# A change to a kernel

A Trainium2 kernel in raw Bass. Each change is traced through the code before it is run; then its result is given, and at the end why.

## The inputs

The reference program's inputs, by name, type and shape:

~~~text
x: float32 [64, 64, 256]
ctx_1024: float32 [64, 256, 256]
mask_Bx1x1xS2_bk0: bool [64, 1, 1, 256]
L0_xattn_Wq: float32 [256, 256]
L0_xattn_Wk: float32 [256, 256]
L0_xattn_Wv: float32 [256, 256]
L0_xattn_Wo: float32 [256, 256]
L0_xattn_rel_bias: float32 [16, 32]
L0_attn_norm_g: float32 [256]
L0_attn_norm_b: float32 [256]
L0_attn_Wq: float32 [256, 1024]
L0_attn_Wkv: float32 [256, 2048]
L0_attn_q_scale: float32 [64]
L0_attn_k_scale: float32 [64]
L0_attn_null_kv: float32 [16, 4, 64]
L0_attn_Wout: float32 [1024, 256]
L0_ffn_wi: float32 [1024, 256]
L0_ffn_bi: float32 [1024]
L0_ffn_wo: float32 [256, 1024]
L0_ffn_bo: float32 [256]
L0_ffn_lora_A: float32 [8, 16, 256]
L0_ffn_lora_B: float32 [8, 1024, 16]
L0_ffn_gate_w: float32 [8, 256]
L0_ffn_gate_b: float32 [8]
~~~

## The kernel

This version passes the check below. Parts that the changes do not touch are left out, as marked.

~~~python
from contextlib import ExitStack
import numpy as np
import concourse.bass as bass
from concourse import mybir
F32, F16 = mybir.dt.float32, mybir.dt.float16
I32, U8 = mybir.dt.int32, mybir.dt.uint8
ALU = mybir.AluOpType
ACT = mybir.ActivationFunctionType
AX = mybir.AxisListType.X
P = 128
B, TQ, TK, D = 64, 64, 256, 256
BU = P // TQ
UNITS = B // BU
KD = D // P
XH, XD = 16, D // 16
XPAIRS = XH // 2
XTILES = BU * XPAIRS
NBUCKET, DIAGS = 32, TQ + TK
AH, AD, NNULL = 16, 64, 2
INNER = AH * AD
AK = TQ + NNULL
APAIRS = AH // 2
FF, E, R = 1024, 8, 16
FC = FF // P
BIAS_ROWS = 36
# ... lines 26 to 30 left out
UP, DOWN = 2.0 ** 8, 2.0 ** -8
TURN_LAG = 3
PV_LAG = 2
QUAD = 4
S_BUFS, PT_BUFS = TURN_LAG + 1, 2 * QUAD
SLOTS = range(-14, 43)
SLOT = dict(
# ... lines 38 to 44 left out
    act_x_split_ctx=(14,), act_x_copy_inv=(39,), act_x_copy_weights=(42,),
    act_x_exp=(1, 1, 3, 3, 3, 11, 12, 12, 12, 19, 22, 24, 27, 27, 27, 28),
    act_x_copy_probs=(3, 3, 3, 11, 12, 12, 12, 14, 21, 22, 28, 28, 28, 31, 42, 42), act_x_merge=(42,),
    act_f_copy_turned=(-3,), act_f_exp=(-2,), act_f_copy_z=(1,), act_f_relu=(3, 22), act_f_split_hid=(23, 27),
# ... lines 49 to 61 stand in the diff
)
PER_UNIT = dict(
    x_loaded=16, ctx_loaded=16, mask_loaded=16, out_stored=16,
# ... lines 65 to 71 stand in the diff
    av_done=2, aq_copied=2, ak_copied=2, av_copied=4, a_squared=4, a_sumsq=2, a_len=4, a_unit=2,
    aq_turned=2, aq_spread=2, ak_turned=2, ak_placed=2, as_done=2, as_biased=4, a_soft=10,
    a_exp=2, ap_turned=4, ap_copied=4, apv_done=2, apv_hi=2, apv_copied=2, ao_done=1, x2_ready=1,
    f_kept=1, f_stats=2, f_rstd=2, f_normed=1, f_turned=1, f_turned_copied=2, z_done=1,
    z_copied=1, f_exp=1, route=9, z_routed=3, z_turned=1, z_turned_copied=2,
# ... lines 77 to 83 stand in the diff
    bucket = (r > 0) * 16 + np.where(np.abs(r) < 8, np.abs(r), far)
    onehot = (bucket[None, :] == np.arange(NBUCKET)[:, None]).astype(np.float32)
    start = 2.0 ** (-2.0 ** (-(np.log2(AH) - 3)))
    slopes = np.array([start * start ** i for i in range(AH)], dtype=np.float32)
    q = np.arange(TQ)[:, None]
    col = np.concatenate([NNULL + np.arange(TQ), np.arange(NNULL)])[None, :]
    dist = -np.abs(col - (q + NNULL)).astype(np.float32)
    alibi = slopes[None, :, None] * dist[:, None, :]
    alibi = np.where((col > q + NNULL)[:, None, :], np.float32(-MASKED), alibi)
    alibi = np.tile(alibi, (BU, 1, 1)).astype(np.float32)
# ... lines 94 to 103 stand in the diff
                c_pick=pick, c_lower=lower)
def build(nc, io, out):
    with ExitStack() as ctx:
        def sb(name, shape, dt=F32):
            return ctx.enter_context(nc.sbuf_tensor(name, shape, dt))
        def bank(name):
            return ctx.enter_context(nc.psum_tensor(name, [P, 512], F32))
        sem = {n: ctx.enter_context(nc.semaphore(n)) for n in (*PER_UNIT, *ONCE)}
        def at(name, u, k):
            return u * PER_UNIT[name] + k
        def seen(u):
            return not isinstance(u, int) or u >= 0
        def lone(eng, name, u, k):
            value = at(name, u, k)
            if not isinstance(value, int):
# ... lines 119 to 121 left out
        def split(name, shape):
            return sb(name, [shape[0], 2, *shape[1:]], F16)
        wq, wk, wv, wo = (split(n, [P, KD, D]) for n in ("wq", "wk", "wv", "wo"))
        a_wq, a_wk, a_wv = (split(n, [P, KD, INNER]) for n in ("a_wq", "a_wk", "a_wv"))
# ... lines 126 to 136 stand in the diff
        reltab = sb("reltab", [XH, DIAGS])
        bias = sb("bias", [P, XPAIRS, TK])
        nulls = sb("nulls", [AH * NNULL, AD])
        null_sq = sb("null_sq", [AH * NNULL, AD])
        null_len, half = sb("null_len", [AH * NNULL, 2]), sb("half", [P, 2 * AH])
        x_ld, x_res, x_n = sb("x_ld", [P, D]), sb("x_res", [P, D]), sb("x_n", [P, D])
        ctxT, mask32, negm = sb("ctxT", [P, KD, BU, TK]), sb("mask32", [32, BU * TK // 4], I32), sb("negm", [32, BU * TK], F16)
        x_st, x_mv, x_rs = sb("x_st", [P, 6]), sb("x_mv", [P, 2]), sb("x_rs", [P, 2])
        ctxS, xnT = split("ctxS", [P, KD, BU * TK]), split("xnT", [P, KD, P])
        qT, kT = split("qT", [P, KD, BU, 2, TQ]), sb("kT", [P, KD, 2, BU, TK], F16)
        v = sb("v", [P, BU * 2, D])
        qst = sb("qst", [P, XPAIRS, BU, 2 * TQ], F16)
# ... lines 149 to 155 stand in the diff
        oT = split("oT", [P, KD, BU, TQ])
        x1 = sb("x1", [P, D])
        a_res, a_x, a_n = sb("a_res", [P, D]), sb("a_x", [P, D]), sb("a_n", [P, D])
        a_st, a_mv, a_rs = sb("a_st", [P, 2, 6]), sb("a_mv", [P, 2, 2]), sb("a_rs", [P, 2, 2])
        aT = split("aT", [P, KD, P])
        a_nT, anT = sb("a_nT", [P, KD, P]), split("anT", [P, KD, P])
# ... lines 162 to 168 stand in the diff
        akT = sb("akT", [P, APAIRS, BU, AK])
        av = sb("av", [AK, BU, INNER])
        aS = sb("aS", [P, AH, AK])
        a_mx, a_sum = sb("a_mx", [P, AH]), sb("a_sum", [P, AH])
        apT, aoT = a_work[0:AK, :].rearrange("p (h t) -> p h t", h=AH), split("aoT", [P, APAIRS, P])
# ... lines 174 to 182 left out
        f_h = sb("f_h", [P, FC, P])
        hT = split("hT", [P, FC, P])
        ps_s = [bank("ps_s0"), bank("ps_s1")]
# ... lines 186 to 189 left out
        table = nc.dram_tensor("table", [XH, TQ, DIAGS], F32)
        table_ap = table.ap()
        k_hbm = nc.dram_tensor("k_hbm", [KD, 2, P, BU * TK], F16)
        q_hbm = nc.dram_tensor("q_hbm", [KD, 2, P, BU * 2 * TQ], F16)
# ... lines 194 to 196 left out
        def due(name, s):
            return [n for n, slot in enumerate(SLOT[name]) if slot == s]
        def last_user(t, bufs):
            return XTILES - 1 - (XTILES - 1 - t) % bufs
# ... lines 201 to 207 left out
        N_CONST = 16
        pieces = [("wkT", 0, D, wk), ("wvT", 0, D, wv), ("wqT", 0, D, wq), ("woT", 0, D, wo),
                  ("a_wq", 0, INNER, a_wq), ("a_wkv", 0, INNER, a_wk), ("a_wkv", INNER, INNER, a_wv),
# ... lines 211 to 221 stand in the diff
                if seen(u - 1):
                    sp.wait_ge(sem["x_normed"], lone(sp, "x_normed", u - 1, 1))
                if seen(u - 1):
                    sp.wait_ge(sem["x_kept"], lone(sp, "x_kept", u - 1, 1))
                sp.dma_start(x_ld[:], io["x"][bass.ts(u, P), :]).then_inc(sem["x_loaded"], 16)
                if seen(u - 1):
                    sp.wait_ge(sem["mask_scaled"], lone(sp, "mask_scaled", u - 1, 1))
                sp.dma_start(mask32[:], io["mask"][bass.ts(u, 1), :].broadcast_to([32, BU * TK // 4])).then_inc(sem["mask_loaded"], 16)
            def load_ctx(u):
                if seen(u - 1):
                    sp.wait_ge(sem["ctx_split"], lone(sp, "ctx_split", u - 1, 2))
                if seen(u - 1):
                    sp.wait_ge(sem["v_done"], lone(sp, "v_done", u - 1, 2))
                sp.dma_start(ctxT[:].rearrange("p c b k -> p (c b k)"),
                             io["ctxT"][bass.ts(u, P), :]).then_inc(sem["ctx_loaded"], 16)
            def stack_mask(u):
                sp.wait_ge(sem["mask_scaled"], lone(sp, "mask_scaled", u, 1))
                if seen(u - 1):
                    sp.wait_ge(sem["scores_done"], lone(sp, "scores_done", u - 1, XTILES))
                sp.dma_start(kst[MASK_ROW:P].rearrange("p n b k -> p n (b k)"),
                             negm[:].unsqueeze(1).broadcast_to([32, XPAIRS, BU * TK])).then_inc(sem["mask_stacked"], 16)
            def get(to, hbm, first, name):
                rows = to.shape[0]
                sp.dma_start(to.rearrange("p (g r) n m -> p g (r n m)", g=KD),
                             hbm.ap().rearrange("g k (r f) n -> (k r) g (f n)", f=4)[first:first + rows])\
                    .then_inc(sem[name], 16)
            def stack_k_out(u):
                if seen(u - 1):
                    sp.wait_ge(sem["k_stacked"], lone(sp, "k_stacked", u - 1, 32))
                sp.wait_ge(sem["k_copied"], lone(sp, "k_copied", u, 2))
                sp.dma_start(k_hbm.ap().rearrange("g k p n -> p (g k) n"),
                             kT[:].rearrange("p g k b n -> p (g k) (b n)")).then_inc(sem["k_out"], 16)
            def stack_q_out(u):
                if seen(u - 1):
                    sp.wait_ge(sem["q_stacked"], lone(sp, "q_stacked", u - 1, 32))
                for k, done in enumerate(("q_hi", "q_spread")):
                    sp.wait_ge(sem[done], lone(sp, done, u, 1))
                    sp.dma_start(q_hbm.ap()[:, k].rearrange("g p n -> p g n"),
                                 qT[:, k].rearrange("p g b h q -> p g (b h q)")).then_inc(sem["q_out"], 16)
            def stack_k_in(u):
                if seen(u - 1):
                    sp.wait_ge(sem["scores_done"], lone(sp, "scores_done", u - 1, XTILES))
                sp.wait_ge(sem["k_out"], lone(sp, "k_out", u, 16))
                get(kst[0:32], k_hbm, 0, "k_stacked")
                get(kst[32:96], k_hbm, 0, "k_stacked")
            def stack_q_in(u):
                if seen(u - 1):
                    sp.wait_ge(sem["scores_done"], lone(sp, "scores_done", u - 1, XTILES))
                sp.wait_ge(sem["q_out"], lone(sp, "q_out", u, 32))
                get(qst[0:64], q_hbm, 0, "q_stacked")
                get(qst[64:96], q_hbm, 0, "q_stacked")
            def const(dst, src):
                sp.dma_start(dst, src).then_inc(sem["consts"], 16)
# ... lines 275 to 304 stand in the diff
            sp.wait_ge(sem["half"], 2)
            const(f_bi[0:4, :], io["f_bi"])
            const(f_bi[32:BIAS_ROWS, :], io["f_bi"])
            const(f_chunk[:], io["c_chunk"])
            const(f_bo2[:], io["f_bo"].partition_broadcast(P))
            const(f_gb[:], io["f_gb"].partition_broadcast(P))
            const(lower[:], io["c_lower"])
            const(a_g[:], io["a_g"])
            const(a_b[:], io["a_b"])
            for h2 in range(2):
                const(a_qs[h2 * AD:(h2 + 1) * AD, :], io["a_qs"])
# ... lines 316 to 335 stand in the diff
                    sp.dma_start(out[bass.ts(u, P), :], f_out[:]).then_inc(sem["out_stored"], 16)
            steps(sp, step)
            sp.wait_ge(sem["out_stored"], 16 * UNITS)
        ALL_CONST = 16 * N_CONST
        @block.tensor
        def _(pe):
            mm, turn = nc.tensor.matmul, nc.tensor.transpose
            def mm3(to, left, right, start, stop, **flags):
                mm(to, left(0), right(0), start=start, stop=False, **flags)
                mm(to, left(0), right(1), start=False, stop=False, **flags)
                return mm(to, left(1), right(0), start=False, stop=stop, **flags)
            def setup_table():
                pe.wait_ge(sem["rel_loaded"], 32)
                mm(ps_s[0][0:XH, 0:DIAGS], relT[:], onehot[:], start=True, stop=True)\
# ... lines 350 to 357 left out
            def x_k(u, g):
                if isinstance(u, int) and u == 0:
                    pe.wait_ge(sem["split_lo"], 1)
                if g == 0:
                    pe.wait_ge(sem["ctx_split"], at("ctx_split", u, 2))
                if seen(u - 1) and g == 0:
                    pe.wait_ge(sem["biased"], at("biased", u - 1, XTILES - 1))
                if seen(u - 1) and g == 1:
                    pe.wait_ge(sem["weights_copied"], at("weights_copied", u - 1, 1))
                for c in range(KD):
                    last = mm3(ps_s[g][:], lambda k: wk[:, k, c, g * P:(g + 1) * P],
                               lambda k: ctxS[:, k, c, :], c == 0, c == KD - 1)
                last.then_inc(sem["k_done"], 1)
            def x_v(u, n):
                if isinstance(u, int) and u == 0:
                    pe.wait_ge(sem["split_lo"], 2)
                if seen(u - 1):
                    pe.wait_ge(sem["probs_copied"], at("probs_copied", u - 1, XTILES - 1 + n))
# ... lines 376 to 389 left out
            def x_q(u):
                if isinstance(u, int) and u == 0:
                    pe.wait_ge(sem["split_lo"], 3)
# ... lines 393 to 399 left out
            def x_scores(u, t):
                b, pair = t // XPAIRS, t % XPAIRS
# ... lines 402 to 406 left out
                elif t >= 2:
                    pe.wait_ge(sem["biased"], at("biased", u, t - 1))
                mm(ps_s[t % 2][:, 0:TK], qst[:, pair, b, :], kst[:, pair, b, :], start=True, stop=True)\
                    .then_inc(sem["scores_done"], 1)
            def x_turn_probs(u, t):
                pe.wait_ge(sem["exp_done"], at("exp_done", u, t + 1))
# ... lines 413 to 419 left out
            def x_pv(u, n):
                b, g = n // KD, n % KD
                pe.wait_ge(sem["probs_copied"], at("probs_copied", u, QUAD * (n + 1)))
# ... lines 423 to 426 left out
                o = ps_o[:, (g * BU + b) * P:(g * BU + b + 1) * P]
                for c in range(2):
                    for p4 in range(QUAD):
                        pair = QUAD * g + p4
                        last = mm(o[32 * p4:32 * p4 + 32, :], v[:, 2 * b + c, pair * 32:(pair + 1) * 32],
                                  pT[:, (QUAD * n + p4) % PT_BUFS, c, :], start=(c == 0), stop=(c == 1))
                last.then_inc(sem["pv_done"], 1)
            def x_turn_inv(u):
                pe.wait_ge(sem["inv_ready"], at("inv_ready", u, 1))
# ... lines 436 to 442 stand in the diff
                            n = ((g * BU + b) * 2 + h2) * TQ
                            last = mm(ps_s[1][:, n:n + TQ], pick[:, b * KD + g, h2, :],
                                      x_invT[:, h2 * TQ:(h2 + 1) * TQ], start=True, stop=True)
                last.then_inc(sem["weights_done"], 1)
# ... lines 447 to 452 left out
            def a_turn(u, n):
# ... lines 454 to 459 left out
                src = (a_x, a_n)[n]
                for c in range(KD):
                    last = turn(ps_a[0][:, (n * KD + c) * P:(n * KD + c + 1) * P],
                                src[:, c * P:(c + 1) * P], ident[:])
# ... lines 464 to 489 left out
            def a_turn_kq(u, which, n):
# ... lines 491 to 496 left out
                for j in range(4):
                    pair = 4 * n + j
                    last = turn(ps_a[1 - n][:, j * P:(j + 1) * P],
                                a_raw[:, which, 2 * pair:2 * pair + 2, :].rearrange("p h d -> p (h d)"),
# ... lines 501 to 589 left out
            pe.wait_ge(sem["first_consts"], 32)
            pe.wait_ge(sem["half"], 4)
            def step(i, do_x, do_a, do_f):
                ua, uf = i - 1, i - 2
                if isinstance(i, int) and i == 1:
                    setup_nulls()
                    pe.wait_ge(sem["split_lo"], len(pieces))
# ... lines 597 to 661 left out
        def _(act):
            go = nc.scalar.activation
            def setup_nulls():
                act.wait_ge(sem["consts"], ALL_CONST)
                act.wait_ge(sem["set_pe"], 2)
                src = ps_a[0][0:AD, 0:AH * NNULL].rearrange("d (pair h n) -> d h pair n", h=2, n=NNULL)
                for h2 in range(2):
                    for b in range(BU):
# ... lines 670 to 676 stand in the diff
                act.wait_ge(sem["ctx_loaded"], at("ctx_loaded", u, 16))
                if seen(u - 1):
                    act.wait_ge(sem["v_done"], at("v_done", u - 1, 2))
                go(ctxS[:, 0].rearrange("p c n -> p (c n)"), ctxT[:].rearrange("p c b k -> p (c b k)"),
                   ACT.Copy).then_inc(sem["ctx_split"], 1)
            def x_copy_turned(u):
                act.wait_ge(sem["x_turned"], at("x_turned", u, 1))
                go(xnT[:, 0].rearrange("p c t -> p (c t)"), ps_f[:, 0:2 * P], ACT.Copy)\
                    .then_inc(sem["x_turned_copied"], 1)
            def x_copy_k(u, g):
# ... lines 687 to 690 left out
                go(kT[:, g, 0].rearrange("p b k -> p (b k)"), ps_s[g][:], ACT.Copy, scale=DOWN)\
                    .then_inc(sem["k_hi"], 1)
            def x_spread_q(u):
# ... lines 694 to 696 left out
                q = ps_f[:, 256:512].rearrange("p (n q) -> p n q", q=TQ)
                for h2 in range(2):
                    rows = slice(h2 * 64, h2 * 64 + 64)
                    last = go(qT[rows, 0, :, :, h2].rearrange("p g b q -> p (g b) q"), q[rows], ACT.Copy, scale=DOWN)
                last.then_inc(sem["q_hi"], 1)
            def x_exp(u, t):
                act.wait_ge(sem["biased"], at("biased", u, t + 1))
                if t == 0:
                    if seen(u - 1):
                        act.wait_ge(sem["inv_ready"], at("inv_ready", u - 1, 1))
                go(S[:, t % S_BUFS, :], S[:, t % S_BUFS, :], ACT.Exp, bias=x_nmx[:, t:t + 1], scale=-1.0,
                   accum_out=x_sum[:, t:t + 1]).then_inc(sem["exp_done"], 1)
            def x_copy_probs(u, t):
                act.wait_ge(sem["probs_turned"], at("probs_turned", u, t + 1))
                if t % QUAD == 0:
                    n = t // QUAD
                    if n >= 2:
                        act.wait_ge(sem["pv_done"], at("pv_done", u, n - 1))
                    elif seen(u - 1):
                        act.wait_ge(sem["pv_done"], at("pv_done", u - 1, XTILES // QUAD - 1 + n))
                go(pT[:, t % PT_BUFS].rearrange("p c m -> p (c m)"), ps_t[t % 2][:, 0:2 * P], ACT.Copy)\
                    .then_inc(sem["probs_copied"], 1)
            def x_copy_v(u, n):
                if n == 0:
                    if seen(u - 1):
                        act.wait_ge(sem["pv_done"], at("pv_done", u - 1, XTILES // QUAD))
                act.wait_ge(sem["v_done"], at("v_done", u, n + 1))
                go(v[:, 2 * n:2 * n + 2, :].rearrange("p t d -> p (t d)"), ps_t[n][:], ACT.Copy,
# ... lines 725 to 736 stand in the diff
                    act.wait_ge(sem["xo_done"], at("xo_done", u - 1, 1))
                go(oT[:, 0].rearrange("p g b q -> p (g b) q"), o_sum.rearrange("p g b q -> p (g b) q"),
                   ACT.Copy).then_inc(sem["merged"], 1)
            def a_copy_turned(u, n):
                act.wait_ge(sem["a_turned"], at("a_turned", u, n + 1))
                if n == 0:
                    if seen(u - 1):
                        act.wait_ge(sem["av_done"], at("av_done", u - 1, 2))
                    go(aT[:, 0].rearrange("p c t -> p (c t)"), ps_a[0][:, 0:2 * P], ACT.Copy)\
                        .then_inc(sem["ax_split"], 1)
                else:
                    if seen(u - 1):
                        act.wait_ge(sem["aq_done"], at("aq_done", u - 1, 2))
                    for c in range(KD):
                        last = go(a_nT[:, c, :], ps_a[0][:, (2 + c) * P:(3 + c) * P], ACT.Identity,
                                  bias=a_b[:, c:c + 1], scale=a_g[:, c:c + 1])
                    last.then_inc(sem["a_turned_copied"], 1)
                    act.wait_ge(sem["a_turned_copied"], at("a_turned_copied", u, 1))
                    go(anT[:, 0].rearrange("p c t -> p (c t)"), a_nT[:].rearrange("p c t -> p (c t)"), ACT.Copy)\
                        .then_inc(sem["an_split"], 1)
            def a_copy_raw(u, which, n):
# ... lines 758 to 762 left out
                go(a_raw[:, which, 8 * n:8 * n + 8, :].rearrange("p h d -> p (h d)"),
                   ps_a[1 - n][:], ACT.Copy, scale=DOWN).then_inc(sem[copied], 1)
                if seen(u - 1) and n == 0:
                    act.wait_ge(sem["a_sumsq"], at("a_sumsq", u - 1, which + 1))
                go(a_sq[:, which, 8 * n:8 * n + 8, :].rearrange("p h d -> p (h d)"),
                   ps_a[1 - n][:], ACT.Square, scale=DOWN).then_inc(sem["a_squared"], 1)
            def a_copy_v(u, n):
# ... lines 770 to 773 left out
                for b in range(BU):
                    go(av[0:TQ, b, n * 512:(n + 1) * 512], ps_a[1 - n][b * TQ:(b + 1) * TQ, :],
                       ACT.Copy, scale=DOWN).then_inc(sem["av_copied"], 1)
            def a_exp(u, half):
                act.wait_ge(sem["a_soft"], at("a_soft", u, 2 * half + 2))
                s = aS[:, 8 * half:8 * half + 8, :].rearrange("p h k -> p (h k)")
                go(s, s, ACT.Exp).then_inc(sem["a_exp"], 1)
            def a_copy_probs(u, n):
# ... lines 782 to 785 left out
                go(apT[:, 4 * n:4 * n + 4, :].rearrange("k h t -> k (h t)"), ps_a[(n + 1) % 2][0:AK, :],
                   ACT.Copy).then_inc(sem["ap_copied"], 1)
            def a_copy_pv(u, n):
# ... lines 789 to 791 left out
                go(aoT[:, 0, 4 * n:4 * n + 4, :].rearrange("p c t -> p (c t)"), ps_a[1 - n][:], ACT.Copy)\
                    .then_inc(sem["apv_hi"], 1)
            def f_copy_turned(u):
# ... lines 795 to 797 left out
                go(fT[:, 0].rearrange("p c t -> p (c t)"), ps_f[:, 0:2 * P], ACT.Copy)\
                    .then_inc(sem["f_turned_copied"], 1)
            def f_exp(u):
                act.wait_ge(sem["route"], at("route", u, 2))
                go(g_e[:], g_s[:], ACT.Exp, bias=g_1[:, 0:1], accum_out=g_1[:, 1:2])\
                    .then_inc(sem["f_exp"], 1)
            def f_copy_z(u):
# ... lines 805 to 807 left out
                go(zT[:, 0].rearrange("p n t -> p (n t)"), ps_f[:, 0:2 * P], ACT.Copy)\
                    .then_inc(sem["z_turned_copied"], 1)
            def f_relu(u, n):
# ... lines 811 to 813 left out
                go(f_h[:, 4 * n:4 * n + 4, :].rearrange("p c t -> p (c t)"), ps_f[:], ACT.Relu)\
                    .then_inc(sem["relu_done"], 1)
            def f_split_hid(u, n):
# ... lines 817 to 819 left out
                go(hT[:, 0, 4 * n:4 * n + 4, :].rearrange("p c t -> p (c t)"),
                   f_h[:, 4 * n:4 * n + 4, :].rearrange("p c t -> p (c t)"), ACT.Copy, scale=DOWN)\
                    .then_inc(sem["hid_hi"], 1)
            def a_spread(u, n):
# ... lines 824 to 827 left out
                go(aqT[:, 4 * n:4 * n + 4, :].rearrange("p c t -> p (c t)"), ps_a[1 - n][:],
                   ACT.Copy, scale=a_qk[:, 0:1]).then_inc(sem["aq_spread"], 1)
            def step(i, do_x, do_a, do_f):
                ua, uf = i - 1, i - 2
                ahead = do_x and not (isinstance(i, int) and i + 1 >= UNITS)
                if isinstance(i, int) and i == 1:
                    setup_nulls()
                    act.wait_ge(sem["set_dve"], 3)
                for s in SLOTS:
                    if do_x:
                        for n in due("act_x_copy_turned", s):
                            x_copy_turned(i)
                        for n in due("act_x_copy_k", s):
                            x_copy_k(i, n)
                        for n in due("act_x_spread_q", s):
# ... lines 843 to 850 stand in the diff
                        for n in due("act_f_exp", s):
                            f_exp(uf)
                        for n in due("act_f_copy_z", s):
# ... lines 854 to 890 left out
            split_hi(0)
            x_split_ctx(0)
            for n in range(1, X_PIECES):
                split_hi(n)
            act.wait_ge(sem["half"], 4)
            steps(act, step)
        @block.vector
        def _(dve):
            tt, ts, stt = nc.vector.tensor_tensor, nc.vector.tensor_scalar, nc.vector.scalar_tensor_tensor
            def setup_table():
                dve.wait_ge(sem["set_pe"], 1)
                nc.vector.tensor_copy(reltab[:], ps_s[0][0:XH, 0:DIAGS]).then_inc(sem["set_dve"], 1)
            def setup():
                dve.wait_ge(sem["consts"], ALL_CONST)
                tt(a_qk[:], a_qs[:], a_ks[:], ALU.mult).then_inc(sem["set_dve"], 1)
                dve.wait_ge(sem["set_dve"], 2)
                ts(a_qk[:], a_qk[:], 8.0, None, ALU.mult).then_inc(sem["set_dve"], 1)
# ... lines 908 to 910 left out
                ts(f_bo2[:], f_bo2[:], 2.0, None, ALU.mult).then_inc(sem["set_dve"], 1)
                ts(f_bis[:], f_bi[:], UP, None, ALU.mult).then_inc(sem["set_dve"], 1)
                dve.wait_ge(sem["set_dve"], 6)
                stt(f_bis[32:BIAS_ROWS, :], f_bi[32:BIAS_ROWS, :], UP, f_bis[32:BIAS_ROWS, :], ALU.mult, ALU.subtract)\
                    .then_inc(sem["set_dve"], 1)
            def split_lo(n):
                dve.wait_ge(sem["split_hi"], n + 1)
                src, hi, lo = staged(n)
                stt(lo, src, UP, hi, ALU.mult, ALU.subtract).then_inc(sem["split_lo"], 1)
            def stats(u, src, st, mv, name, k):
                nc.vector.bn_stats(st, src).then_inc(sem[name], 1)
                dve.wait_ge(sem[name], lone(dve, name, u, 2 * k + 1))
                nc.vector.bn_aggr(mv, st).then_inc(sem[name], 1)
            def norm(src, dst, mv, rs):
                return ts(dst, src, mv[:, 0:1], rs[:, 1:2], ALU.subtract, ALU.mult)
# ... lines 926 to 933 left out
            def rest(to, of, less):
                return tt(to, of, less, ALU.subtract)
# ... lines 936 to 939 left out
            def x_spread_q(u):
                dve.wait_ge(sem["q_hi"], at("q_hi", u, 1))
                q = ps_f[:, 256:512].rearrange("p (n q) -> p n q", q=TQ)
                for h2 in range(2):
                    rows = slice(h2 * 64, h2 * 64 + 64)
                    hi, lo = (qT[rows, k, :, :, h2].rearrange("p g b q -> p (g b) q") for k in range(2))
                    last = stt(lo, q[rows], DOWN, hi, ALU.mult, ALU.subtract)
                last.then_inc(sem["q_spread"], 1)
            def x_split_k(u, g):
                dve.wait_ge(sem["k_hi"], at("k_hi", u, g + 1))
                hi, lo = (kT[:, g, k].rearrange("p b k -> p (b k)") for k in range(2))
# ... lines 951 to 956 stand in the diff
                elif seen(u - 1):
                    dve.wait_ge(sem["probs_turned"], lone(dve, "probs_turned", u - 1, last_user(t, S_BUFS) + 1))
                nc.vector.tensor_tensor_reduce(
                    out=S[:, t % S_BUFS, :], in0=ps_s[t % 2][:, 0:TK], in1=bias[:, pair, :], scale=-1.0,
                    scalar=BIG, op0=ALU.add, op1=ALU.min, accum_out=x_nmx[:, t:t + 1])\
                    .then_inc(sem["biased"], 1)
            def x_invert(u):
# ... lines 964 to 970 stand in the diff
                tt(o_all[:].rearrange("p g b h q -> p (g b h q)"), ps_o[:], weights[:], ALU.mult)\
                    .then_inc(sem["weighted"], 1)
                dve.wait_ge(sem["weighted"], at("weighted", u, 1))
                halves = [o_all[:, :, :, h2].rearrange("p g b q -> p (g b) q") for h2 in range(2)]
# ... lines 975 to 977 left out
            def x_residual(u):
# ... lines 979 to 984 left out
                stt(x1[:], ps_o[:, 0:D], DOWN, x_res[:], ALU.mult, ALU.add).then_inc(sem["x1_ready"], 1)
            def a_stats(u, k):
                src = (x1, a_x)[k]
# ... lines 988 to 991 left out
                stats(u, src[:], a_st[:, k], a_mv[:, k], "a_stats", k)
            def a_norm(u, k):
                src, dst = ((x1, a_x), (a_x, a_n))[k]
# ... lines 995 to 997 left out
                norm(src[:], dst[:], a_mv[:, k], a_rs[:, k]).then_inc(sem["a_normed"], 1)
# ... lines 999 to 1010 left out
            def a_unit(u, which):
                dve.wait_ge(sem["a_len"], at("a_len", u, 2 * which + 2))
                tt(a_raw[:, which], a_raw[:, which],
                   a_len[:, which, :].unsqueeze(2).broadcast_to([P, AH, AD]), ALU.mult)\
                    .then_inc(sem["a_unit"], 1)
            def a_place_keys(u, n):
# ... lines 1017 to 1020 left out
                nc.vector.tensor_copy(
                    akT[:, 4 * n:4 * n + 4, :, 0:TQ],
                    ps_a[1 - n][:].rearrange("p (j b t) -> p j b t", j=4, b=BU)).then_inc(sem["ak_placed"], 1)
            def a_bias(u, n):
                part, h2 = n // 2, n % 2
# ... lines 1026 to 1029 left out
                heads = slice(8 * part + h2, 8 * part + 8, 2)
                tt(aS[:, heads, :], ps_a[1 - h2][:, 0:4 * AK].rearrange("p (h k) -> p h k", h=4),
                   alibi[:, heads, :], ALU.add).then_inc(sem["as_biased"], 1)
            def a_softmax_top(u, part):
                h = slice(8 * part, 8 * part + 8)
                dve.wait_ge(sem["as_biased"], at("as_biased", u, 2 * part + 2))
                nc.vector.tensor_reduce(a_mx[:, h], aS[:, h, :], AX, ALU.max).then_inc(sem["a_soft"], 1)
# ... lines 1037 to 1039 left out
            def a_softmax_end(u, part):
                h = slice(8 * part, 8 * part + 8)
                dve.wait_ge(sem["a_exp"], at("a_exp", u, part + 1))
                nc.vector.tensor_reduce(a_sum[:, h], aS[:, h, :], AX, ALU.add).then_inc(sem["a_soft"], 1)
                dve.wait_ge(sem["a_soft"], at("a_soft", u, 4 + 3 * part + 1))
                nc.vector.reciprocal(a_sum[:, h], a_sum[:, h]).then_inc(sem["a_soft"], 1)
# ... lines 1046 to 1048 left out
            def a_split_pv(u, n):
                dve.wait_ge(sem["apv_hi"], at("apv_hi", u, n + 1))
                hi, lo = (aoT[:, k, 4 * n:4 * n + 4, :].rearrange("p c t -> p (c t)") for k in range(2))
                rest(lo, ps_a[1 - n][:], hi).then_inc(sem["apv_copied"], 1)
            def a_residual(u):
# ... lines 1054 to 1059 left out
                stt(x2[:], ps_a[1][:, 0:D], DOWN, a_res[:], ALU.mult, ALU.add).then_inc(sem["x2_ready"], 1)
# ... lines 1061 to 1076 left out
            def f_logits(u):
# ... lines 1078 to 1080 left out
                ts(z[:, 0:P], ps_f[:, 0:P], DOWN, None, ALU.mult).then_inc(sem["z_copied"], 1)
                stt(g_s[:], ps_f[:, P:P + E], DOWN, f_gb[:], ALU.mult, ALU.add).then_inc(sem["route"], 1)
# ... lines 1083 to 1085 left out
            def f_route(u):
                dve.wait_ge(sem["f_exp"], at("f_exp", u, 1))
                nc.vector.reciprocal(g_1[:, 2:3], g_1[:, 1:2]).then_inc(sem["route"], 1)
                dve.wait_ge(sem["route"], at("route", u, 3))
                ts(g_s[:], g_e[:], g_1[:, 2:3], None, ALU.mult).then_inc(sem["route"], 1)
                dve.wait_ge(sem["route"], at("route", u, 4))
                mine = g_s[:].unsqueeze(2).broadcast_to([P, E, E])
                other = g_s[:].unsqueeze(1).broadcast_to([P, E, E])
# ... lines 1094 to 1096 left out
                tt(g_eq[:], g_eq[:], lower[:], ALU.mult).then_inc(sem["route"], 1)
# ... lines 1098 to 1106 left out
                stt(g_top[:], g_rank[:], 2.0, g_s[:], ALU.is_lt, ALU.mult, accum_out=g_1[:, 3:4])\
# ... lines 1108 to 1112 left out
                for n in range(2):
                    tt(zr[:, n], zs, g_sel[:, n, :].unsqueeze(2).broadcast_to([P, E, R]), ALU.mult)\
                        .then_inc(sem["z_routed"], 1)
                dve.wait_ge(sem["z_routed"], at("z_routed", u, 2))
                tt(zr[:, 2], zr[:, 1], zr[:, 0], ALU.subtract).then_inc(sem["z_routed"], 1)
            def f_second(u, n):
                dve.wait_ge(sem["hid_second"], at("hid_second", u, n + 1))
                h = f_h[:, 4 * n:4 * n + 4, :].rearrange("p c t -> p (c t)")
                stt(h, ps_f[:], 0.0, h, ALU.max, ALU.add).then_inc(sem["hid_ready"], 1)
            def f_split_hid(u, n):
                dve.wait_ge(sem["hid_hi"], at("hid_hi", u, n + 1))
                c = slice(4 * n, 4 * n + 4)
                stt(hT[:, 1, c, :], f_h[:, c, :], DOWN, hT[:, 0, c, :], ALU.mult, ALU.subtract)\
                    .then_inc(sem["hid_split"], 1)
            def f_final(u):
# ... lines 1128 to 1130 left out
                stt(f_out[:], ps_f[:, 0:D], DOWN, f_bo2[:], ALU.mult, ALU.add).then_inc(sem["y_sum"], 1)
                dve.wait_ge(sem["y_sum"], at("y_sum", u, 1))
                dve.wait_ge(sem["f_kept"], at("f_kept", u, 1))
                stt(f_out[:], f_out[:], g_1[:, 3:4], f_res[:], ALU.mult, ALU.add)\
                    .then_inc(sem["out_ready"], 1)
            setup_table()
            x_stats(0)
            split_lo(0)
# ... lines 1139 to 1145 stand in the diff
                ahead = do_x and not (isinstance(i, int) and i + 1 >= UNITS)
                for s in SLOTS:
                    if do_a:
# ... lines 1149 to 1171 left out
                    if do_f:
                        for n in due("dve_f_split_turned", s):
                            f_split_turned(uf)
                        for n in due("dve_f_logits", s):
                            f_logits(uf)
                        for n in due("dve_f_route", s):
# ... lines 1178 to 1185 stand in the diff
                        for n in due("dve_a_lengths", s):
                            a_lengths(ua, n)
                        for n in due("dve_a_unit", s):
# ... lines 1189 to 1206 left out
                    if ahead:
                        for n in due("dve_x_stats", s):
                            x_stats(i + 1)
                        for n in due("dve_x_norm", s):
                            x_norm(i + 1)
                    if do_x:
                        for t in due("dve_x_bias", s):
# ... lines 1214 to 1219 stand in the diff
                    setup()
            steps(dve, step)
        @block.gpsimd
        def _(pool):
            tt, ts = nc.gpsimd.tensor_tensor, nc.gpsimd.tensor_scalar
            def setup():
                pool.memset(half[:], -0.5).then_inc(sem["half"], 1)
                pool.memset(f_bi[:], 0.0).then_inc(sem["half"], 1)
                pool.wait_ge(sem["half"], 2)
                pool.memset(qst[MASK_ROW:P], KEEP).then_inc(sem["half"], 1)
                pool.wait_ge(sem["half"], 3)
                pool.memset(qT[:], 0.0).then_inc(sem["half"], 1)
                pool.wait_ge(sem["half"], 4)
                pool.memset(x_inv[:], 0.0).then_inc(sem["half"], 1)
                pool.wait_ge(sem["half"], 5)
            def setup_nulls():
                pool.wait_ge(sem["consts"], ALL_CONST)
                tt(null_sq[:], nulls[:], nulls[:], ALU.mult).then_inc(sem["set_pool"], 1)
                pool.wait_ge(sem["set_dve"], 4)
                ts(null_len[:, 1:2], null_len[:, 0:1], 1e-24, None, ALU.max).then_inc(sem["half"], 1)
                pool.wait_ge(sem["half"], 6)
                tt(null_len[:, 1:2], null_len[:, 1:2], half[0:32, 0:1], ALU.pow).then_inc(sem["half"], 1)
                pool.wait_ge(sem["half"], 7)
                ts(nulls[:], nulls[:], null_len[:, 1:2], None, ALU.mult).then_inc(sem["set_pool"], 1)
            def rstd(u, mv, rs, stats, done, k):
# ... lines 1245 to 1247 left out
                tt(rs[:, 1:2], rs[:, 0:1], half[:, 0:1], ALU.pow).then_inc(sem[done], 1)
# ... lines 1249 to 1252 left out
            def x_split_ctx(u):
                pool.wait_ge(sem["ctx_split"], lone(pool, "ctx_split", u, 1))
                tt(ctxS[:, 1].rearrange("p c n -> p (c n)"), ctxT[:].rearrange("p c b k -> p (c b k)"),
                   ctxS[:, 0].rearrange("p c n -> p (c n)"), ALU.subtract).then_inc(sem["ctx_split"], 1)
# ... lines 1257 to 1261 left out
            def x_mask(u):
# ... lines 1263 to 1265 left out
                ts(negm[:], mask32[:].bitcast(U8), KEEP, -KEEP, ALU.mult, ALU.add).then_inc(sem["mask_scaled"], 1)
# ... lines 1267 to 1275 left out
            def a_length(u, which):
# ... lines 1277 to 1282 left out
                tt(ln, ln, half[:, 0:AH], ALU.pow).then_inc(sem["a_len"], 1)
# ... lines 1284 to 1329 left out
def kernel(**inputs):
# ... lines 1331 to 1337 left out
    arrays = dict(
# ... lines 1339 to 1349 left out
        f_bi=a["L0_ffn_bi"].reshape(2, 4, P).transpose(1, 0, 2).reshape(4, 2 * P), f_bo=a["L0_ffn_bo"], f_gb=a["L0_ffn_gate_b"],
# ... lines 1351 to 1356 left out
    io = {k: nc.dram_tensor("in_" + k, val.shape, mybir.dt.from_np(val.dtype), kind="ExternalInput").ap()
# ... lines 1358 to 1362 left out
~~~

## The check

Each version is built for the chip and then run in the instruction-level simulator with its race detector on. The run must end, and the outputs must be finite and agree with the reference within bounds. A version can fail by a data race, a semaphore race, a deadlock, NaN or inf, wrong values, a read of memory that it has not written, or a refusal by the build. The simulator fills memory that was never written with NaN and refuses most reads of bytes that still belong to an earlier tile. The race detector takes semaphore waits and drains, with what follows from them, as order. Queue order serves between TensorE's matmuls and transposes, except in the row-tile case below; on another engine it does not order a compute instruction's write after an earlier compute instruction's read, whatever the distance. It also counts as data races, when nothing orders them, two engines on one PSUM bank and 32-partition quadrant, reads included; two matmuls from different row tiles of one tiling mode into one bank and quadrant; and two Pool instructions in which different Q7 cores both read or both write the same 16 partitions, the cores being counted from each operand's start partition. A wait on an engine's compute instruction covers its earlier compute instructions. Most reads of SBUF or PSUM bytes last written under another tensor's name are refused, padding included.

## Change 1, to the kernel above

~~~diff
--- before.py
+++ after.py
@@ -49,13 +49,14 @@
     act_a_copy_turned=(-12, -3), act_a_copy_k=(-3, 0), act_a_copy_q=(0, 0), act_a_copy_v=(1, 1),
     act_a_spread=(6, 8), act_a_exp=(14, 22), act_a_copy_probs=(24, 24, 27, 27), act_a_copy_pv=(28, 28),
     dve_x_residual=(-11,), dve_x_split_turned=(-9,), dve_x_split_k=(-14, -10), dve_x_spread_q=(-6,),
-    dve_x_stats=(31,), dve_x_norm=(40,), dve_x_inv=(36,),
+    dve_x_stats=(31,), dve_x_norm=(40,), dve_x_inv=(36,), dve_x_split_inv=(39,),
     dve_x_bias=(-5, -4, -4, -3, -2, 5, 5, 5, 5, 8, 22, 26, 26, 26, 27, 28), dve_x_merge=(42,),
     dve_a_residual=(-8,), dve_a_stats=(-11, -8), dve_a_norm=(-9, -6), dve_a_split_turned=(-8, -6),
     dve_a_lengths=(-5, -5), dve_a_unit=(-3, 4), dve_a_place_keys=(-1, 1), dve_a_bias=(7, 8, 17, 19),
     dve_a_softmax_top=(11, 23), dve_a_softmax_end=(26, 26), dve_a_split_pv=(35, 38),
     dve_f_stats=(-8,), dve_f_norm=(-6,), dve_f_split_turned=(-6,), dve_f_logits=(-6,), dve_f_route=(-5,),
     dve_f_split_z=(-4,), dve_f_second=(5, 27), dve_f_split_hid=(27, 28), dve_f_final=(42,),
+    act_split=(4, 6, 8, 10, 12, 14, 16, 18), dve_split=(5, 7, 9, 11, 13, 15, 17, 19),
     pool_f_rstd=(-13,), pool_f_keep=(16,),
     pool_a_rstd=(-14, -12), pool_a_length=(5, 5), pool_a_keep=(37,),
     pool_x_keep=(15,), pool_x_rstd=(15,), pool_x_mask=(35,), pool_x_split_ctx=(32,),
@@ -65,7 +66,7 @@
     x_stats=2, x_rstd=2, x_normed=1, x_kept=1, x_turned=1, x_turned_copied=2, ctx_split=2, q_done=1,
     q_hi=1, q_spread=1, k_done=2, k_hi=2, k_copied=2, v_done=2, v_copied=2, mask_scaled=1, mask_stacked=16,
     k_out=16, q_out=32, k_stacked=32, q_stacked=32,
-    scores_done=XTILES, biased=XTILES, exp_done=XTILES, inv_ready=1, inv_turned=1, inv_copied=1, weights_done=1, weights_copied=1,
+    scores_done=XTILES, biased=XTILES, exp_done=XTILES, inv_ready=1, inv_turned=1, inv_copied=2, weights_done=1, weights_copied=1,
     probs_turned=XTILES, probs_copied=XTILES, pv_done=XTILES // QUAD, weighted=1, summed=1, merged=2, xo_done=1,
     x1_ready=1,
     a_kept=1, a_stats=4, a_rstd=4, a_normed=2, a_turned=2, a_turned_copied=1, ax_split=2, an_split=2, aq_done=2, ak_done=2,
@@ -77,7 +78,7 @@
     hid_first=2, relu_done=2, hid_second=2, hid_ready=2, hid_hi=2, hid_split=2, y_done=1, y_sum=1, out_ready=1,
 )
 ONCE = ("consts", "rel_loaded", "first_consts", "table_stored", "table_loaded", "set_pe", "set_act", "set_dve", "set_pool",
-        "half", "staged0", "staged1", "split_hi", "split_lo")
+        "half", "split_hi", "split_lo", *(f"staged{n}" for n in range(12)))
 def constants():
     r = np.arange(DIAGS) - (TQ - 1)
     far = 8 + sum((np.abs(r) >= t).astype(np.int64) for t in (12, 16, 23, 32, 46, 64, 91))
@@ -94,10 +95,11 @@
     row = np.arange(P)
     tile, half = np.arange(P)[:, None, None, None], np.arange(2)[None, None, :, None]
     place = np.arange(XTILES // QUAD)[None, :, None, None]
-    pick = ((tile // QUAD == place) & (tile % QUAD == row // 32) & (row // XD % 2 == half)).astype(np.float32)
+    tile = tile % (P // 2)
+    pick = ((tile // QUAD == place) & (tile % QUAD == row // 32) & (row // XD % 2 == half)).astype(np.float16)
     lower = np.tile((np.arange(E)[None, :] < np.arange(E)[:, None]).astype(np.float32)[None],
                     (P, 1, 1))
-    chunk = np.zeros((BIAS_ROWS, 4, P), dtype=np.float16)
+    chunk = np.zeros((P, 4, P), dtype=np.float16)
     for j in range(4):
         chunk[[j, 32 + j], j, :] = 1
     return dict(c_chunk=chunk, c_ident=np.eye(P, dtype=np.float32), c_onehot=onehot, c_alibi=alibi,
@@ -126,11 +128,11 @@
         a_wo = split("a_wo", [P, APAIRS, D])
         f_wi, f_wo = split("f_wi", [P, KD, FF]), split("f_wo", [P, FC, D])
         f_loraB, f_zw = split("f_loraB", [P, FF]), split("f_zw", [P, KD, P + E])
-        f_bi, f_bis = sb("f_bi", [BIAS_ROWS, 2 * P]), sb("f_bis", [BIAS_ROWS, 2 * P], F16)
-        f_chunk = sb("f_chunk", [BIAS_ROWS, 4, P], F16)
+        f_bi, f_bis = sb("f_bi", [P, 2 * P]), sb("f_bis", [P, 2 * P], F16)
+        f_chunk = sb("f_chunk", [P, 4, P], F16)
         f_bo2, f_gb = sb("f_bo2", [P, D]), sb("f_gb", [P, E])
         ident, alibi = sb("ident", [P, P]), sb("alibi", [P, AH, AK])
-        pick = sb("pick", [P, XTILES // QUAD, 2, P])
+        pick = sb("pick", [P, XTILES // QUAD, 2, P], F16)
         lower = sb("lower", [P, E, E])
         a_g, a_b, a_qs, a_ks = sb("a_g", [P, KD]), sb("a_b", [P, KD]), sb("a_qs", [P, 1]), sb("a_ks", [P, 1])
         relT, onehot = sb("relT", [NBUCKET, XH]), sb("onehot", [NBUCKET, DIAGS])
@@ -149,7 +151,7 @@
         kst = sb("kst", [P, XPAIRS, BU, TK], F16)
         S = sb("S", [P, S_BUFS, TK])
         x_nmx, x_sum, x_inv = sb("x_nmx", [P, XTILES]), sb("x_sum", [P, XTILES]), sb("x_inv", [P, P])
-        x_invT, weights = sb("x_invT", [P, P]), sb("weights", [P, 2 * BU * 2 * TQ])
+        x_invT, weights = sb("x_invT", [P, P], F16), sb("weights", [P, 2 * BU * 2 * TQ])
         pT = sb("pT", [P, PT_BUFS, 2, P])
         o_all = sb("o_all", [P, KD, BU, 2, TQ])
         o_sum = o_all[:, :, :, 0, :]
@@ -162,7 +164,6 @@
         a_raw = sb("a_raw", [P, 2, AH, AD])
         a_work = sb("a_work", [P, 2 * INNER])
         a_sq = a_work[:].rearrange("p (n h d) -> p n h d", n=2, h=AH)
-        stage = (a_raw[:].rearrange("p n h d -> p (n h d)"), a_work)
         a_len = sb("a_len", [P, 2, AH])
         a_qk = sb("a_qk", [P, 1])
         aqT = sb("aqT", [P, APAIRS, P])
@@ -211,11 +212,18 @@
                   ("a_wo", 0, D, a_wo), ("f_zwT", 0, P + E, f_zw), ("f_wiT", 0, FF, f_wi),
                   ("f_loraB", 0, FF, f_loraB), ("f_woT", 0, D, f_wo)]
         X_PIECES, A_PIECES = 4, 8
+        raw = a_raw[:].rearrange("p n h d -> p (n h d)")
+        lent_wo = f_wo[:].rearrange("p k c n -> p (k c n)").bitcast(F32)
+        lent_wi = f_wi[:].rearrange("p k c n -> p (k c n)").bitcast(F32)
+        lent_h = f_h[:].rearrange("p c t -> p (c t)")
+        lent_aS = aS[:].rearrange("p h k -> p (h k)")
+        places = [(raw[:, 512 * n:512 * (n + 1)], 0) for n in range(X_PIECES)] + [
+            (a_work[:], 0), (lent_wo, 0), (lent_wi, 0), (raw, 4), (lent_h, 0), (a_work[:], 5), (lent_aS, 0), (raw, 8)]
         def staged(n):
             dst = pieces[n][3]
             hi, lo = ((dst[:, k].rearrange("p c n -> p (c n)") if len(dst.shape) == 4 else dst[:, k])
                       for k in range(2))
-            return stage[n % 2][:, 0:hi.shape[1]], hi, lo
+            return places[n][0][:, 0:hi.shape[1]], hi, lo
         @block.sync
         def _(sp):
             def load(u):
@@ -275,30 +283,27 @@
                 const.n += 1
             const.n = 0
             def piece(n):
-                if n >= 2:
-                    sp.wait_ge(sem["split_lo"], n - 1)
+                if places[n][1]:
+                    sp.wait_ge(sem["split_lo"], places[n][1])
                 name, first, cols, _ = pieces[n]
                 src = io[name][:, first:first + cols].rearrange("(c p) n -> p c n", p=P)
                 to = staged(n)[0].rearrange("p (c n) -> p c n", n=cols)
-                sp.dma_start(to, src).then_inc(sem["staged1" if n % 2 else "staged0"], 16)
+                sp.dma_start(to, src).then_inc(sem[f"staged{n}"], 16)
             sp.dma_start(relT[:], io["relT"]).then_inc(sem["rel_loaded"], 16)
             sp.dma_start(onehot[:], io["c_onehot"]).then_inc(sem["rel_loaded"], 16)
+            piece(0)
+            load_ctx(0)
             load(0)
-            load_ctx(0)
-            piece(0)
             piece(1)
+            piece(2)
             sp.dma_start(ident[:], io["c_ident"]).then_inc(sem["first_consts"], 16)
-            sp.dma_start(pick[:], io["c_pick"]).then_inc(sem["first_consts"], 16)
             sp.wait_ge(sem["set_dve"], 1)
             sp.dma_start(table_ap, reltab[:].unsqueeze(1).broadcast_to([XH, TQ, DIAGS]))\
                 .then_inc(sem["table_stored"], 16)
-            for n in range(2, X_PIECES):
-                piece(n)
-            sp.wait_ge(sem["table_stored"], 16)
-            for h2 in range(2):
-                src = bass.AP(table_ap.tensor, h2 * TQ * DIAGS + TQ - 1,
-                              [[DIAGS - 1, TQ], [2 * TQ * DIAGS, XPAIRS], [1, TK]])
-                sp.dma_start(bias[h2 * TQ:(h2 + 1) * TQ, :, :], src).then_inc(sem["table_loaded"], 16)
+            piece(3)
+            sp.dma_start(pick[:], io["c_pick"]).then_inc(sem["first_consts"], 16)
+            piece(4)
+            piece(5)
             const(nulls[:], io["null_k"])
             const(av[TQ:AK, 0, :], io["null_v"])
             const(av[TQ:AK, 1, :], io["null_v"])
@@ -316,20 +321,30 @@
                 const(a_ks[h2 * AD:(h2 + 1) * AD, :], io["a_ks"])
             const(alibi[:], io["c_alibi"])
             assert const.n == N_CONST
+            def gather_bias():
+                sp.wait_ge(sem["table_stored"], 16)
+                for h2 in range(2):
+                    src = bass.AP(table_ap.tensor, h2 * TQ * DIAGS + TQ - 1,
+                                  [[DIAGS - 1, TQ], [2 * TQ * DIAGS, XPAIRS], [1, TK]])
+                    sp.dma_start(bias[h2 * TQ:(h2 + 1) * TQ, :, :], src).then_inc(sem["table_loaded"], 16)
             def step(i, do_x, do_a, do_f):
                 if do_x:
                     stack_mask(i)
                     stack_k_out(i)
+                    if isinstance(i, int) and i == 0:
+                        gather_bias()
                     stack_q_out(i)
                     stack_k_in(i)
                     stack_q_in(i)
                 ahead = do_x and not (isinstance(i, int) and i + 1 >= UNITS)
+                if isinstance(i, int) and i == 0:
+                    for n in (6, 8, 10, 7, 9):
+                        piece(n)
                 if ahead:
                     load(i + 1)
                     load_ctx(i + 1)
                 if isinstance(i, int) and i == 0:
-                    for n in range(X_PIECES, len(pieces)):
-                        piece(n)
+                    piece(11)
                 if do_f:
                     u = i - 2
                     sp.wait_ge(sem["out_ready"], lone(sp, "out_ready", u, 1))
@@ -436,7 +451,7 @@
                 pe.wait_ge(sem["biased"], at("biased", u, XTILES))
                 turn(ps_s[1][:, 0:P], x_inv[:], ident[:]).then_inc(sem["inv_turned"], 1)
             def x_spread_inv(u):
-                pe.wait_ge(sem["inv_copied"], at("inv_copied", u, 1))
+                pe.wait_ge(sem["inv_copied"], at("inv_copied", u, 2))
                 for h2 in range(2):
                     for b in range(BU):
                         for g in range(KD):
@@ -670,7 +685,9 @@
                         last = go(akT[h2 * AD:(h2 + 1) * AD, :, b, TQ:AK], src[:, h2], ACT.Copy)
                 last.then_inc(sem["set_act"], 1)
             def split_hi(n):
-                act.wait_ge(sem["staged1" if n % 2 else "staged0"], 16 * (n // 2 + 1))
+                act.wait_ge(sem[f"staged{n}"], 16)
+                if n == 9:
+                    act.wait_ge(sem["split_lo"], 7)
                 src, hi, _ = staged(n)
                 go(hi, src, ACT.Copy, scale=UP).then_inc(sem["split_hi"], 1)
             def x_split_ctx(u):
@@ -725,12 +742,14 @@
                    scale=DOWN).then_inc(sem["v_copied"], 1)
             def x_copy_inv(u):
                 act.wait_ge(sem["inv_turned"], at("inv_turned", u, 1))
-                go(x_invT[:], ps_s[1][:, 0:P], ACT.Copy).then_inc(sem["inv_copied"], 1)
+                if seen(u - 1):
+                    act.wait_ge(sem["weights_done"], at("weights_done", u - 1, 1))
+                go(x_invT[:], ps_s[1][:, 0:P], ACT.Copy, scale=UP).then_inc(sem["inv_copied"], 1)
             def x_copy_weights(u):
                 act.wait_ge(sem["weights_done"], at("weights_done", u, 1))
                 if seen(u - 1):
                     act.wait_ge(sem["weighted"], at("weighted", u - 1, 1))
-                go(weights[:], ps_s[1][:], ACT.Copy).then_inc(sem["weights_copied"], 1)
+                go(weights[:], ps_s[1][:], ACT.Copy, scale=DOWN).then_inc(sem["weights_copied"], 1)
             def x_merge(u):
                 act.wait_ge(sem["summed"], at("summed", u, 1))
                 if seen(u - 1):
@@ -843,8 +862,9 @@
                             x_spread_q(i)
                         for n in due("act_x_copy_v", s):
                             x_copy_v(i, n)
-                    if isinstance(i, int) and i == 0 and 2 <= s // 2 < 2 + len(pieces) - X_PIECES and s % 2 == 0:
-                        split_hi(X_PIECES + s // 2 - 2)
+                    if isinstance(i, int) and i == 0:
+                        for n in due("act_split", s):
+                            split_hi(X_PIECES + n)
                     if do_f:
                         for n in due("act_f_copy_turned", s):
                             f_copy_turned(uf)
@@ -951,6 +971,8 @@
                 stt(lo, ps_s[g][:], DOWN, hi, ALU.mult, ALU.subtract).then_inc(sem["k_copied"], 1)
             def x_bias(u, t):
                 b, pair = t // XPAIRS, t % XPAIRS
+                if isinstance(u, int) and u == 0 and t == 0:
+                    dve.wait_ge(sem["table_loaded"], 32)
                 dve.wait_ge(sem["scores_done"], lone(dve, "scores_done", u, t + 1))
                 if t >= S_BUFS:
                     dve.wait_ge(sem["probs_turned"], lone(dve, "probs_turned", u, t - S_BUFS + 1))
@@ -964,7 +986,14 @@
                 dve.wait_ge(sem["exp_done"], at("exp_done", u, XTILES))
                 if seen(u - 1):
                     dve.wait_ge(sem["inv_turned"], at("inv_turned", u - 1, 1))
-                nc.vector.reciprocal(x_inv[:, 0:XTILES], x_sum[:]).then_inc(sem["inv_ready"], 1)
+                twice = x_inv[:].rearrange("p (n w) -> p n w", n=2)[:, :, 0:XTILES]
+                nc.vector.reciprocal(twice, x_sum[:].unsqueeze(1).broadcast_to([P, 2, XTILES]))\
+                    .then_inc(sem["inv_ready"], 1)
+            def x_split_inv(u):
+                dve.wait_ge(sem["inv_copied"], at("inv_copied", u, 1))
+                half_rows = slice(P // 2, P)
+                stt(x_invT[half_rows, :], ps_s[1][half_rows, 0:P], UP, x_invT[half_rows, :], ALU.mult, ALU.subtract)\
+                    .then_inc(sem["inv_copied"], 1)
             def x_merge(u):
                 dve.wait_ge(sem["weights_copied"], at("weights_copied", u, 1))
                 dve.wait_ge(sem["pv_done"], at("pv_done", u, XTILES // QUAD))
@@ -1139,7 +1168,6 @@
             x_norm(0)
             for n in range(1, X_PIECES):
                 split_lo(n)
-            dve.wait_ge(sem["table_loaded"], 32)
             dve.wait_ge(sem["half"], 5)
             def step(i, do_x, do_a, do_f):
                 ua, uf = i - 1, i - 2
@@ -1178,8 +1206,9 @@
                             f_route(uf)
                         for n in due("dve_f_split_z", s):
                             f_split_z(uf)
-                    if isinstance(i, int) and i == 0 and 2 <= s // 2 < 2 + len(pieces) - X_PIECES and s % 2 == 1:
-                        split_lo(X_PIECES + s // 2 - 2)
+                    if isinstance(i, int) and i == 0:
+                        for n in due("dve_split", s):
+                            split_lo(X_PIECES + n)
                     if do_a:
                         for n in due("dve_a_split_turned", s):
                             a_split_turned(ua, n)
@@ -1214,6 +1243,8 @@
                             x_bias(i, t)
                         for n in due("dve_x_inv", s):
                             x_invert(i)
+                        for n in due("dve_x_split_inv", s):
+                            x_split_inv(i)
                         for n in due("dve_x_merge", s):
                             x_merge(i)
                 if isinstance(i, int) and i == 0:
~~~

### Trace

1. Hunks in order.
 - SLOT gains `dve_x_split_inv=(39,)`, `act_split` and `dve_split`, eight entries each.
 - PER_UNIT: `inv_copied` goes from 1 to 2. ONCE: `staged0/1` become `staged0..11`.
 - Constants: `pick` repeats with period 64 and is fp16; `chunk` has 128 rows.
 - Buffers: `f_bi`, `f_bis`, `f_chunk` get 128 rows; `pick` and `x_invT` become F16; `stage` goes.
 - Staging: `places` lends `a_raw`, `a_work`, `f_wo`, `f_wi`, `f_h`, `aS`.
 - Sync queue: new load order, `gather_bias` in step 0, pieces 6, 8, 10, 7, 9 before the next load and 11 after it.
 - PE: `x_spread_inv` waits for 2 copies.
 - ACT: per-piece waits, one `split_lo` wait at n=9, UP/DOWN scales, a `weights_done` wait.
 - DVE: `table_loaded` wait moved to `x_bias`, doubled reciprocal, new `x_split_inv`.

2. Slots and semaphores. The old condition gave ACT even slots 4..18 and DVE odd slots 5..19; the tuples give the same for pieces 4..11. The printed PER_UNIT names number 96 and ONCE now has 24, so 120, against the 256 on the core in the Trainium skill's overview, of which some are reserved. SBUF shrinks per partition: `pick` 4096 to 2048 bytes, `x_invT` 512 to 256; extra rows cost nothing.

3. Bias rows. Is anything in rows 36..127 unwritten? `pool.memset(f_bi[:], 0.0)` covers 128 rows, the two consts follow `half` 2, and `ts(f_bis[:], f_bi[:], UP, ...)` writes all 128. `f_chunk[:]` is loaded from a (128,4,128) array, zero outside rows 0..3 and 32..35. A contraction over 36 or 128 rows gives the same sum.

4. Piece sizes in fp32. Pieces 0..3: 512 each, quarters of `raw` (2048). Piece 4 (`a_wq`) 2048 in `a_work`. Piece 5 (`a_wk`) 2048 in `f_wo`, which has 2*8*256 = 4096 fp16 = 2048 fp32. Piece 6 (`a_wv`) 2048 in `f_wi`, 2*2*1024 fp16 = 2048 fp32. Piece 7 (`a_wo`) 2048 in `raw`. Piece 8 2*136 = 272 in `f_h` (1024). Piece 9 (`f_wi`) 2048 in `a_work`. Piece 10 1024 in `aS` (16*66 = 1056). Piece 11 (`f_wo`) 2048 in `raw`. All fit. The bitcast views belong to the same tensors, so no foreign name is read.

5. Reuse of the places. Piece 7 waits `split_lo` 4, so pieces 0..3 have been read by DVE, and by ACT through `split_hi`. Piece 9 waits 5, so piece 4 is done. Piece 11 waits 8, so piece 7 is done. Each chain also orders the earlier DMA write through `staged{n}`.

6. Does a weight destination overwrite a lent source? `split_hi(9)` writes `f_wi[:, 0]`, which holds piece 6; `act.wait_ge(sem["split_lo"], 7)` means pieces 0..6 are done. `split_hi(11)` writes `f_wo[:, 0]`, holding piece 5; the same earlier ACT wait covers it. DVE writes `f_wi[:, 1]` and `f_wo[:, 1]` after `split_hi` 10 and 12, which follow that ACT wait. Closed, ACT's and DVE's earlier reads included.

7. Later owners of lent memory. `aS` is written first by `a_bias` in step 1, after PE scores; `f_h` by `f_relu` in step 2; `a_raw` and `a_work` by ACT in step 1. PE at i == 1 has `pe.wait_ge(sem["split_lo"], len(pieces))` = 12 before the products these depend on. The hidden waits of `a_bias` and `f_relu` are not shown, but their data come from those PE products.

8. Can the new ACT wait close a cycle? ACT slot 14 needs DVE slot 9 (`split_lo(6)`). Before that DVE has `x_bias(9)` at slot 8, which waits `probs_turned` 9-4+1 = 6, so the turn of tile 5. That needs `exp(5)`, ACT slot 11, and a free `ps_t[1]` from the copy of tile 3, slot 11. `split_lo(6)` needs `split_hi(6)`, slot 8. A `pv(0)` in between needs copies 0..3, slot 11. All lie before ACT slot 14, so no cycle.

9. Sync queue in step 0. Piece 6 comes after `stack_q_in(0)`, which depends on slots up to -3. Pieces 7 and 9 wait for `split_lo` 4 and 5, DVE slot 5 at the latest. ACT slots 8, 10, 12, 14, 16 need 6, 7, 8, 9, 10, all issued without a need for them. Piece 11 follows `load(1)`, which waits for `x_normed(0)`, `x_kept(0)` and `mask_scaled(0)`, and `load_ctx(1)`, which waits for `ctx_split(0)` and `v_done(0)`. Nothing printed ties these waits to ACT slot 18.

10. Prologue order. `pick` now follows `sp.wait_ge(sem["set_dve"], 1)`, and PE waits `first_consts` 32. Does PE's table product come before that wait? If it came after, the chain pick, `set_dve`, `set_pe`, PE would close. The call of PE's `setup_table()` is in left-out lines; in its definition the product waits only for `rel_loaded` 32. DVE calls its own `setup_table()` first. This stays the one open order, with no printed line against it.

11. Bias gather. DVE no longer waits for `table_loaded` in the prologue. `gather_bias` sits behind `stack_k_out(0)`, which needs `k_copied` 2 from DVE slots -14 and -10. The moved wait is at `x_bias(0, 0)`, slot -5, after those, so the old place would have deadlocked and the new one does not. The gather waits `table_stored` 16 before reading DRAM. The only printed reader of `bias` is `x_bias`, later tiles following the first on DVE. The table product in `ps_s[0]` is safe from `x_k(0, 0)`: PE waits `split_lo` 1, which DVE gives after its table copy.

12. Doubled inverses. `x_inv` viewed as (2, 64) takes reciprocals in columns 0..15 and 64..79; the rest is zero from Pool, and DVE waits `half` 5. After the turn they are rows 0..15 and 64..79 of `ps_s[1]`. ACT writes 256*inv in fp16 to all rows, then DVE replaces rows 64..127 by 256*inv minus the rounded value. Zero rows stay zero. `pick` matches tile%64, so tile 5 is picked from rows 5 and 69: hi plus lo. Copying with DOWN restores the scale. The row maximum makes the sum of 256 exponentials lie between 1 and 256, so 256*inv lies between 1 and 256, well inside fp16.

13. Legality of the new DVE instruction: one PSUM input, one SBUF input, SBUF output, all from partition 64. The Trainium skill's PSUM page allows one PSUM tensor input for VectorE, and an fp32 read. Both matmul operands are fp16. The eight products in `ps_s[1]` each have start and stop on disjoint columns, so clearing bits harms no sum.

14. Order around `inv_copied`. Unit 0: ACT makes 1, DVE waits 1 and makes 2, PE waits 2. Unit 1: ACT first waits `weights_done` of unit 0, so 3 cannot precede 2; DVE waits 3, PE 4. This also orders `x_invT` rewrites after PE reads. ACT, DVE and PE touch `ps_s[1]` strictly one after another, so no bank conflict. `x_inv` is rewritten after `inv_turned` of the earlier unit.

15. Could DVE slot 39 block what PE needs before the inverse turn? DVE after it has only `x_norm(u+1)` at 40 and the merge at 42. `dve_x_split_turned` is at -9 of the next step, which suggests, but does not prove, that the PE turn of x lies beyond the inverse. PE slots are left out, but nothing printed contradicts it.

16. Weighing. No certain fault was found. The riskiest new access is writing `f_wi` over the staged piece 6, closed by `act.wait_ge(sem["split_lo"], 7)`. The leftover risk is the unseen PE order against `pick` in step 10, a hang if it fell the other way. The forecast is a pass.

Verdict before the run: it passes the check (chance of passing: 87 in 100).

### Result

The version passed the check.

## Why change 1 passed

A near version failed with a data race:

~~~text
RaceCondition: Single-core race (core 0)
WRITE(f_wi) without proper synchronization with prior op READ(f_wi) which is DVE instruction #36, but this WRITE is only synchronized with DVE instructions through #35.
Prior Instruction I-4167 : DVE TensorScalarPtr wait:S[split_hi]>=7 out=[dt.float16@a_wv_set+2048:[[4096, 128], [1, 2048]]] in=[dt.float32@f_wi_set:[[2048, 128], [1, 2048]], 256, dt.float16@a_wv_set:[[4096, 128], [1, 2048]]] op0=AluOpType.mult reverse0=False op1=AluOpType.subtract reverse1=False apply_transpose=False is_tensor_scalar_addr=False is_scalar_tensor_tensor=True is_tensor_tensor_scan=False negate_second_output=False  update:S[split_lo]++1
[cut]
~~~

From that version to this one:

~~~diff
--- before.py
+++ after.py
@@ -687,4 +687,6 @@
             def split_hi(n):
                 act.wait_ge(sem[f"staged{n}"], 16)
+                if n == 9:
+                    act.wait_ge(sem["split_lo"], 7)
                 src, hi, _ = staged(n)
                 go(hi, src, ACT.Copy, scale=UP).then_inc(sem["split_hi"], 1)
~~~

`places` puts the fp32 source of piece 6 (`a_wv`) in `lent_wi`, the bytes of `f_wi`. That buffer is also the destination of piece 9: `split_hi(9)` on ACT writes `f_wi[:, 0]`, while `split_lo(6)` on DVE reads the source there.

ACT's `staged9` wait leads back only to `sp.wait_ge(sem["split_lo"], places[n][1])` with value 5, the release of `a_work`. That covers DVE's reads for pieces 0 to 4, not piece 6. Slots 9 on DVE and 14 on ACT are places in two queues, not an order between engines. `if n == 9: act.wait_ge(sem["split_lo"], 7)` supplies the order, since value 7 means pieces 0 to 6 are split.

The near version lacks only that wait. Its message names the reader: I-4167 waits `S[split_hi]>=7`, reads `f_wi` as fp32 and writes `a_wv`, which is `split_lo(6)`. The writer is not named; it is likely `split_hi(9)`. The write was ordered only through DVE #35, and the read is #36.

Piece 5 in `f_wo` has its own cover: piece 11 is loaded after `split_lo` 8.

The deciding rule, that a write after another engine's read needs a wait chain covering that read, comes from the stated check and the message. By the Trainium skill's overview, engines synchronize only through semaphores, so the wait matters on a chip too; that was not run.

The trace in hindsight. The forecast was right. Step 6 decided it: it found the destination over the lent source and closed it with `act.wait_ge(sem["split_lo"], 7)`, the very line the near version lacks. Step 8 showed that this wait closes no cycle.

Step 15 is false: "DVE after it has only `x_norm(u+1)` at 40 and the merge at 42". The printed table also has `dve_f_final=(42,)`.

Step 10 rested on left-out lines for the PE order of the table product against the `first_consts` wait. Steps 7 and 15 rested on them in part. The pass settles step 10's hang, and for this run shows no hang or race from the hidden waits of steps 7 and 15.

To carry over. When a staged source is lent the bytes of a later weight buffer, check that the first write of that buffer as a destination waits for every engine's last read of the lent source; the wait that frees the new piece's own staging place may cover fewer pieces.
